# A change to a kernel

A Trainium2 kernel in raw Bass. Each change is traced through the code before it is run; then its result is given, and at the end why.

## The inputs

From the reference program:

~~~python
kernel_name = 'mk_metaformer_d1_conv_nchw512_r4_e4b340'
~~~

The reference program's inputs, by name, type and shape:

~~~text
x: float32 [16, 128, 32, 32]
L0_conv_Wq: float32 [8, 128, 16]
L0_conv_Wk: float32 [8, 128, 16]
L0_conv_Wv: float32 [8, 128, 16]
L0_conv_Wproj: float32 [128, 128]
L0_conv_bproj: float32 [128]
L0_ffn_w_gating: float32 [128, 16]
L0_ffn_w1: float32 [16, 128, 512]
L0_ffn_w2: float32 [16, 512, 128]
~~~

## The kernel

This version passes the check below. Parts that the changes do not touch are left out, as marked.

~~~python
from contextlib import ExitStack
import concourse.bass as bass
from concourse import mybir
FP32 = mybir.dt.float32
BF16 = mybir.dt.bfloat16
I32 = mybir.dt.int32
ALU = mybir.AluOpType
ACT = mybir.ActivationFunctionType
AX = mybir.AxisListType
P = 128
B, C, T = 16, 128, 1024
H, D = 8, 16
HG = 4
G = H // HG
TB = T // P
HALF = T // 2
SCALE = 1.0 / float(D) ** 0.5
LN1_EPS, LN2_EPS = 1e-6, 1e-5
STAGES = G * 2
UNITS = TB * HG
SLOTS = STAGES * UNITS
# ... lines 22 to 24 left out
ALL_STAGES = B * STAGES
Q_PART = (0, 0, 1, 1, 0, 2)
K_PART = (0, 1, 0, 1, 2, 0)
STACK = 16 * len(Q_PART)
MPARTS = 2
MROWS = MPARTS * HG
# ... lines 31 to 42 left out
def wait(eng, sem, value):
    if isinstance(value, int) and value <= 0:
        return
    eng.wait_ge(sem, value)
# ... lines 47 to 52 left out
def metaformer(nc, x, wq, wk, wv, wproj, bproj, wgate, w1, w2, out):
    ctx = ExitStack()
    with ctx:
# ... lines 56 to 64 left out
        arena_a = sb("arena_a", [P, PRING * HALF])
# ... lines 66 to 69 left out
        arena_b = sb("arena_b", [P, 2 * G * HG * T], BF16)
        stacks = arena_b[:, :].rearrange("p (o g h t) -> p o g h t", o=2, g=G, h=HG)
        qs, ks = stacks[:, 0], stacks[:, 1]
# ... lines 73 to 97 left out
        qk_f = sb("qk_f", [P, 2, HALF])
        v_st = sb("v_st", [P, TB, H, D])
        v_pad = sb("v_pad", [P, TB, H, 32])
        o_t = sb("o_t", [P, HALF // 32, 32])
        o_n = sb("o_n", [P, HALF // 32, 32])
        o_rec = sb("o_rec", [P, HALF // 32])
        m_red = sb("m_red", [P, 2, UNITS])
        m_neg = sb("m_neg", [P, 2, HG * HG])
        m_rest = sb("m_rest", [P, HG * HG])
        m_parts = sb("m_parts", [P, HG, MPARTS, HG], BF16)
        m_row = sb("m_row", [P, HALF], BF16)
# ... lines 109 to 119 left out
        before = counts[:, 0:TB * 3 * E].rearrange("p (j m e) -> p j m e", j=TB, m=3)
# ... lines 121 to 152 left out
        banks = ctx.enter_context(nc.psum_tensor("banks", [P, 8, HALF], FP32))
# ... lines 154 to 181 left out
        m_loaded = sem("m_loaded")
# ... lines 183 to 197 left out
        lg_taken = sem("lg_taken")
        gate_shifted = sem("gate_shifted")
        gate_exp = sem("gate_exp")
        route_a = sem("route_a")
# ... lines 202 to 215 left out
        w2_loaded = sem("w2_loaded")
        blk_loaded = [sem(f"blk_loaded{s}") for s in range(XR)]
        blk_tr = sem("blk_tr")
        blk_tr_copied = sem("blk_tr_copied")
        w1_copied = sem("w1_copied")
        w2_copied = sem("w2_copied")
        hid_psum = sem("hid_psum")
        hid_done = sem("hid_done")
        y_psum = sem("y_psum")
        dest_copied = sem("dest_copied")
        y_scaled = sem("y_scaled")
        y_stored = [sem(f"y_stored{s}") for s in range(XR)]
        y_loaded = [sem(f"y_loaded{s}") for s in range(2)]
        y_summed = sem("y_summed")
        yt_psum = sem("yt_psum")
        out_ready = sem("out_ready")
        out_stored = [sem(f"out_stored{s}") for s in range(2)]
        gp_passed = sem("gp_passed")
        sp_passed = sem("sp_passed")
        dve_passed = sem("dve_passed")
        SETUP = 27
        WEIGHTS = (2 + 1 + H + 1 + 1) * 16
        END_BLOCKS = BLOCKS - 1
        block = ctx.enter_context(nc.Block())
        @block.sync
        def _(sp):
            def load_x(b):
                wait_apart(sp, sp_passed, xt_psum, 2 * b)
                sp.dma_start(x_in[:, :], x_v[b] if isinstance(b, int) else x_v[bass.ds(b, 1)].rearrange(
                    "a c t -> (a c) t")).then_inc(x_loaded, 16)
            def load_res(b):
                wait_apart(sp, sp_passed, x1_stored, 16 * b)
                wait_apart(sp, sp_passed, lg_psum, b)
                wait_apart(sp, sp_passed, tt_psum, 2 * b)
                sp.dma_start(res[:, :], x_v[b] if isinstance(b, int) else x_v[bass.ds(b, 1)].rearrange(
                    "a c t -> (a c) t")).then_inc(res_loaded, 16)
            def stack(b, g):
                wait_apart(sp, sp_passed, qk_parts, 20 * (b + 1))
                wait_apart(sp, sp_passed, scores_ready, SLOTS * (b - 1) + 2 * UNITS * (g + 1))
                for o, part in ((0, Q_PART), (1, K_PART)):
                    for r, level in enumerate(part):
                        sp.dma_start(stacks[16 * r:16 * r + 16, o, g, :, :],
                                     parts[64 * g:64 * g + 64, o, level, :]).then_inc(stacked[g], 16)
# ... lines 259 to 267 stand in the diff
                    "p a t -> p (a t)")
                sp.dma_start(dst, x1[:, :]).then_inc(x1_stored, 16)
            for o, w in ((0, wq), (1, wk)):
                sp.dma_start(wq_in[:, o], w.rearrange("h c d -> c h d")).then_inc(weights_in, 16)
            sp.dma_start(x_in[:, :], x_v[0]).then_inc(x_loaded, 16)
            sp.dma_start(wv_sb[:, :, :], wv.rearrange("h c d -> c h d")).then_inc(weights_in, 16)
            sp.dma_start(bias[:, :], bproj.rearrange("(a c) -> a c", a=1).to_broadcast([P, C])).then_inc(weights_in, 16)
            sp.dma_start(wg_sb[:, :], wgate).then_inc(weights_in, 16)
            sp.wait_ge(setup, SETUP)
            for h in range(H):
                q = 32 * (h % HG)
                sp.dma_start(wp_sb[q:q + D, h // HG, :], wproj[h * D:(h + 1) * D, :]).then_inc(weights_in, 16)
            stack(0, 0)
            load_x(1)
            load_m(0, 0)
            def batch(b, first, last):
                stack(b, 1)
                if not first:
                    store_x1(b - 1)
                load_m(b, 1)
                if not last:
                    wait_apart(sp, sp_passed, xt_psum, 2 * (b + 2))
                    if not (isinstance(b, int) and b + 2 >= B):
                        load_x(b + 2)
                load_m(b, 2)
                if not last:
                    stack(b + 1, 0)
                load_res(b)
                load_m(b, 3)
                if not last:
                    load_m(b, 4)
            batch(0, True, False)
            with sp.Fori(1, B - 2) as b:
                batch(b, False, False)
            batch(B - 2, False, False)
            batch(B - 1, False, True)
            sp.wait_ge(pv_done, 32 * B)
            sp.dma_start(w1_all, w1.rearrange("e d h -> d e h")).then_inc(w1_loaded, 16)
            sp.dma_start(w2_all, w2.rearrange("e (c p) d -> p e c d", p=P)).then_inc(w2_loaded, 16)
            store_x1(B - 1)
            sp.wait_ge(tab_steps, TAB_STEPS)
            for n in range(2):
                sp.dma_start(table_dram[n].rearrange("(p c) -> p c", p=P), blk_i[:, n, :]).then_inc(tab_out, 16)
# ... lines 311 to 352 left out
        def _(gp):
# ... lines 354 to 379 left out
            for g in range(G):
                gp.wait_ge(setup, n)
                step(nc.gpsimd.memset(ks[STACK:STACK + MROWS, g, :, :], 0.0))
                for part in range(MPARTS):
                    eye(ks, ks[STACK:STACK + MROWS, g, :, :], [[-1, HG], [0, T]], 1, -HG * part, ALU.not_equal, 1.0)
# ... lines 385 to 408 left out
            def split_qk(b, i):
                o, half = i // 2, i % 2
                cols = slice(half * HALF, (half + 1) * HALF)
# ... lines 412 to 425 left out
            def place_v(b, g):
                wait_apart(gp, gp_passed, v_copied, 2 * (b + 1))
                wait_apart(gp, gp_passed, pv_done, 32 * b - 32 + 16 * (g + 1))
                nc.gpsimd.tensor_scalar(v_pad[:, :, HG * g:HG * g + HG, 0:D], v_st[:, :, HG * g:HG * g + HG, :],
                                        1.0, 0.0, ALU.mult, ALU.add).then_inc(v_placed, 1)
            def split_m(b, s):
                k = STAGES * b + s
                neg = m_neg[:, s % 2, :].rearrange("p (t h) -> p t h", t=HG)
                rest = m_rest[:, :].rearrange("p (t h) -> p t h", t=HG)
# ... lines 435 to 442 left out
            def add_bias(b):
                wait_apart(gp, gp_passed, res_loaded, 16 * (b + 1))
                r3 = res[:, :].rearrange("p (j c) -> p j c", j=TB)
                nc.gpsimd.tensor_tensor(out=r3, in0=r3, in1=bias[:, :].unsqueeze(1).to_broadcast([P, TB, C]),
# ... lines 447 to 493 left out
                batch(b, False, False)
            batch(B - 1, False, True)
            add_bias(B - 1)
            normalise_tokens(B - 1)
            scatter(B - 1, 0)
            scatter(B - 1, 1)
            gp.wait_ge(pads_ready, 1)
            gp.dma_start(sorted_rows[E * REG:E * REG + P, :], pad_row[:, :]).then_inc(pads_written, 16)
            for e in range(E):
                nc.gpsimd.indirect_dma_start(
                    out=sorted_rows[:, :], out_offset=bass.IndirectOffsetOnAxis(ap=pad_place[:, e:e + 1], axis=0),
                    in_=pad_row[:, :], in_offset=None).then_inc(pads_written, 16)
            def scatter_y(r, s):
                wait_apart(gp, gp_passed, y_scaled, XR * r + s + 1)
                wait_apart(gp, gp_passed, dest_copied, XR * r + s + 1)
                nc.gpsimd.indirect_dma_start(
                    out=expert_out[:, :], out_offset=bass.IndirectOffsetOnAxis(ap=blk_dest[:, s:s + 1], axis=0),
                    in_=blk_y[:, s, :], in_offset=None, bounds_check=2 * B * T - 1,
                    oob_is_err=False).then_inc(y_stored[s], 16)
            with gp.Fori(0, BLOCKS // XR) as r:
                for s in range(XR):
                    scatter_y(r, s)
        @block.scalar
        def _(act):
            def exp_unit(b, u):
                wait(act, scores_ready, SLOTS * b + u + 1)
                if u % 4 == 0:
                    wait(act, pv_done, 32 * b + (u - PRING) // 4 + 1)
                nc.scalar.activation(probs[:, u % PRING, :], ps_score[:, u % RING, :], ACT.Exp,
                                     scale=SCALE).then_inc(exp_done, 1)
            def copy_xt(b, half):
                wait(act, xt_psum, 2 * b + half + 1)
                wait(act, v_psum, 2 * b)
                nc.scalar.activation(xt[:, 4 * half:4 * half + 4, :],
                                     misc[:, :].rearrange("p (j c) -> p j c", j=4), ACT.Copy).then_inc(xt_copied, 1)
            def copy_qk(b, i):
                wait(act, qk_psum, 4 * b + i + 1)
                wait(act, qk_parts, 20 * b + 5 * (i - 1))
                nc.scalar.activation(qk_f[:, i % 2, :], misc[:, :], ACT.Copy).then_inc(qk_copied, 1)
            def copy_v(b, half):
                wait(act, v_psum, 2 * b + half + 1)
                wait(act, v_placed, 2 * b)
                nc.scalar.activation(v_st[:, 4 * half:4 * half + 4, :, :].rearrange("p j h d -> p j (h d)"),
                                     misc[:, :].rearrange("p (j n) -> p j n", j=4), ACT.Copy).then_inc(v_copied, 1)
# ... lines 538 to 544 stand in the diff
                wait(act, tt_psum, 2 * b + half + 1)
                wait(act, rows_normed, TB * b)
                nc.scalar.activation(tok[:, 4 * half:4 * half + 4, :],
                                     misc[:, :].rearrange("p (j c) -> p j c", j=4), ACT.Copy).then_inc(tok_copied, 1)
            def gate_exponentials(b):
                wait(act, gate_shifted, b + 1)
                nc.scalar.activation(tmp[:, :, :], gat[:, :, :], ACT.Exp).then_inc(gate_exp, 1)
            def copy_rows(b):
                wait(act, rows_normed, TB * (b + 1))
                wait(act, scattered, 256 * b)
                nc.scalar.activation(rows[:, 1, :, 0:C], rows[:, 0, :, 0:C], ACT.Copy).then_inc(rows_copied, 1)
            copy_xt(0, 0)
            copy_xt(0, 1)
            for i in range(4):
                copy_qk(0, i)
            copy_v(0, 0)
            copy_v(0, 1)
            copy_m(0, 0)
            def batch(b, first, last):
                for u in range(SLOTS):
                    exp_unit(b, u)
                    if not last:
                        if u == 2:
# ... lines 568 to 574 stand in the diff
                        if u == 42:
                            copy_qk(b + 1, 2)
                        if u == 46:
                            copy_qk(b + 1, 3)
                        if u == 50:
                            copy_v(b + 1, 0)
                        if u == 54:
                            copy_v(b + 1, 1)
                    if not first:
                        if u == 30:
                            copy_tokens(b - 1, 0)
                        if u == 34:
                            copy_tokens(b - 1, 1)
                        if u == 64:
# ... lines 589 to 595 stand in the diff
                batch(b, False, False)
            batch(B - 1, False, True)
            copy_tokens(B - 1, 0)
            copy_tokens(B - 1, 1)
            copy_rows(B - 1)
            gate_exponentials(B - 1)
            def copy_block(r, s):
                i = XR * r + s
                wait(act, blk_tr, i + 1)
                wait(act, hid_psum, i - 1)
                nc.scalar.activation(blk_xt[:, s % 2, :], ps_xt[:, s % 2, 0:P], ACT.Copy).then_inc(blk_tr_copied, 1)
            def block_relu(r, s):
                i = XR * r + s
                wait(act, hid_psum, i + 1)
                wait(act, y_psum, i - 1)
                nc.scalar.activation(hid[:, s % 2, :], ps_h[:, s % 2, :], ACT.Relu).then_inc(hid_done, 1)
            copy_block(0, 0)
            for s in range(XR):
                copy_block(0, s + 1)
                block_relu(0, s)
            with act.Fori(1, BLOCKS // XR - 1) as r:
                for s in range(XR):
                    copy_block(r, s + 1)
                    block_relu(r, s)
            for s in range(XR):
                if s < XR - 1:
                    copy_block(BLOCKS // XR - 1, s + 1)
                block_relu(BLOCKS // XR - 1, s)
        @block.vector
        def _(dve):
            dve.wait_ge(setup, SETUP)
            at_i = 0
            for dst, num in ((e_rev[:, :, :].rearrange("p j e -> p (j e)"), TB * E), (reg_base[:, :], E),
                             (dest_f[:, :, :].rearrange("p j k -> p (j k)"), TB * 2), (part_no[:, :], 1),
                             (blk_no[:, :], 3)):
                nc.vector.tensor_copy(dst, iota_i[:, at_i:at_i + num]).then_inc(setup_v, 1)
                at_i += num
            nc.vector.tensor_copy(base[:, :], iota_i[:, TB * E:TB * E + E]).then_inc(setup_v, 1)
            dve.wait_ge(weights_in, WEIGHTS)
            for o in range(2):
                nc.vector.tensor_copy(wq_r[:, o, :].rearrange("c (g d h) -> c g d h", g=G, d=D),
                                      wq_in[:, o].rearrange("c (g h) d -> c g d h", g=G)).then_inc(setup_v, 1)
            dve.wait_ge(wg_mean, 1)
# ... lines 639 to 642 left out
            def take_max(b, m):
                s, u = m // UNITS, m % UNITS
# ... lines 645 to 647 left out
            def row_maxima(b, s):
                k = STAGES * b + s
                wait(dve, max_taken, UNITS * (k + 1))
                wait(dve, m_split, 3 * (k - 1))
                nc.vector.tensor_reduce(out=m_neg[:, s % 2, :],
                                        in_=m_red[:, s % 2, :].rearrange("p (n s) -> p n s", s=2),
                                        axis=AX.X, op=ALU.max, negate=True).then_inc(m_ready, 1)
            def divide(b, s, step):
                k = STAGES * b + s
                g, half = s % STAGES // 2, s % 2
                wait(dve, norm_steps, 4 * k + step)
                if step == 0:
                    wait(dve, pv_done, 8 * (k + 1))
                    nc.vector.transpose(o_t[:, :, :].rearrange("p n d -> p (n d)"), ps_pv[:, :]).then_inc(norm_steps, 1)
                if step == 1:
                    nc.vector.reciprocal(o_rec[:, :], o_t[:, :, D]).then_inc(norm_steps, 1)
                if step == 2:
                    nc.vector.tensor_tensor(out=o_n[:, :, 0:D], in0=o_t[:, :, 0:D],
                                            in1=o_rec[:, :].unsqueeze(2).to_broadcast([P, HALF // 32, D]),
                                            op=ALU.mult).then_inc(norm_steps, 1)
                if step == 3:
                    wait(dve, pj_psum, 2 * b if s >= 0 else 2 * (b - 1))
                    nc.vector.transpose(att[:, g, half * HALF:(half + 1) * HALF],
                                        o_n[:, :, :].rearrange("p n d -> p (n d)")).then_inc(norm_steps, 1)
            def norm_stats(b, which, copied, done, half):
                src = xt if which == 0 else tok
                wait(dve, copied, 2 * b + half + 1)
                for j in range(4 * half, 4 * half + 4):
                    nc.vector.bn_stats(stats[:, which, j, :], src[:, j, :]).then_inc(done, 1)
                if half:
                    wait_apart(dve, dve_passed, done, 16 * b + TB)
                    for j in range(TB):
                        nc.vector.bn_aggr(mean_var[:, which, j, :], stats[:, which, j:j + 1, :]).then_inc(done, 1)
            def add_residual(b, half):
                cols = slice(half * HALF, (half + 1) * HALF)
                wait(dve, pj_psum, 2 * b + half + 1)
                wait(dve, res_ready, b + 1)
                nc.vector.tensor_tensor(out=x1[:, cols], in0=misc[:, :], in1=res[:, cols],
                                        op=ALU.add).then_inc(x1_ready, 1)
            def wide(t, n=E):
                return t.unsqueeze(2).to_broadcast([P, TB, n])
            def choose(b):
                count = [0]
# ... lines 691 to 696 stand in the diff
                wait(dve, ln2_scale, 3 * (b + 1))
                nc.vector.tensor_tensor(out=gat[:, :, :], in0=misc[:, 0:TB * E].rearrange("p (j e) -> p j e", j=TB),
# ... lines 699 to 744 stand in the diff
                m1, m2, m2s = (masks[:, :, i, :] for i in range(3))
                wait(dve, cs_psum, b + 1)
# ... lines 747 to 773 stand in the diff
                nc.vector.tensor_copy(place[:, :, :], small[:, 8:10, :]).then_inc(routed, 1)
                wait(dve, dest_next, b + 1)
                assert count[0] == ROUTE_B, count
            for half in range(2):
                norm_stats(0, 0, xt_copied, ln1_stats, half)
            for m in range(LEAD):
                take_max(0, m)
                if m == UNITS:
                    row_maxima(0, 0)
            def batch(b, first, last):
                for u in range(SLOTS):
                    m = u + LEAD
                    if not (last and m >= SLOTS):
                        take_max(b, m)
                    if m % UNITS == 0 and not (last and m > SLOTS):
                        row_maxima(b, m // UNITS - 1)
                    if 4 <= u % UNITS < 8 and not (first and u < UNITS):
                        divide(b, u // UNITS - 1, u % UNITS - 4)
                    if not last:
                        if u == 3:
                            norm_stats(b + 1, 0, xt_copied, ln1_stats, 0)
                        if u == 8:
                            norm_stats(b + 1, 0, xt_copied, ln1_stats, 1)
                    if not first:
                        if u == 13:
                            add_residual(b - 1, 0)
                        if u == 17:
                            add_residual(b - 1, 1)
                        if u == 31:
                            norm_stats(b - 1, 1, tok_copied, ln2_stats, 0)
                        if u == 35:
# ... lines 805 to 814 stand in the diff
            batch(B - 1, False, True)
            for step in range(4):
                divide(B, -1, step)
            add_residual(B - 1, 0)
            add_residual(B - 1, 1)
# ... lines 820 to 827 stand in the diff
                nonlocal tabs
                tabs += 1
                inst.then_inc(tab_steps, 1)
                dve.wait_ge(tab_steps, tabs)
            rows_n, blocks_n, ends = (blk_f[:, i, 0:E] for i in range(3))
            le = blk_f[:, 3, :].rearrange("p (c e) -> p c e", c=3)
            lb = blk_f[:, 4, :].rearrange("p (c e) -> p c e", c=3)
            e_of, before_of, row_of = (blk_f[:, 5, 3 * i:3 * i + 3] for i in range(3))
            def three(t):
                return t.unsqueeze(1).to_broadcast([P, 3, E])
            tab(nc.vector.tensor_tensor(out=rows_n, in0=base[:, :], in1=reg_base[:, :], op=ALU.subtract))
            tab(nc.vector.tensor_scalar(blk_n[:, :], rows_n, float(P - 1), None, ALU.add))
            tab(nc.vector.tensor_single_scalar(blk_n[:, :], blk_n[:, :], 7, op=ALU.logical_shift_right))
            tab(nc.vector.tensor_copy(blocks_n, blk_n[:, :]))
            tab(nc.vector.tensor_tensor_scan(out=ends, data0=ones_e[:, :], data1=blocks_n, initial=0.0,
                                             op0=ALU.mult, op1=ALU.add))
            tab(nc.vector.tensor_tensor(out=le, in0=three(ends), in1=blk_no[:, :].unsqueeze(2).to_broadcast([P, 3, E]),
                                        op=ALU.is_le))
            tab(nc.vector.tensor_reduce(out=e_of, in_=le, axis=AX.X, op=ALU.add))
            tab(nc.vector.tensor_tensor(out=lb, in0=le, in1=three(blocks_n), op=ALU.mult))
            tab(nc.vector.tensor_reduce(out=before_of, in_=lb, axis=AX.X, op=ALU.add))
            tab(nc.vector.tensor_tensor(out=row_of, in0=blk_no[:, :], in1=before_of, op=ALU.subtract))
            tab(nc.vector.tensor_scalar(row_of, row_of, float(P), None, ALU.mult))
            tab(nc.vector.tensor_scalar(before_of, e_of, float(REG), None, ALU.mult))
            tab(nc.vector.tensor_tensor(out=row_of, in0=row_of, in1=before_of, op=ALU.add))
            tab(nc.vector.tensor_scalar(blk_i[:, 1, :], row_of, float(E * REG), None, ALU.min))
            tab(nc.vector.tensor_scalar(blk_i[:, 0, :], e_of, float(E - 1), None, ALU.min))
            assert tabs == TAB_STEPS, tabs
            dve.wait_ge(tab_in, 16)
            dve.wait_ge(w1_loaded, 16)
            dve.wait_ge(w2_loaded, 16)
            dve.wait_ge(pj_psum, 2 * B)
            e_regs = [dve.alloc_register(f"expert{s}") for s in range(XR)]
            def experts_of(i):
                dve.reg_load(e_regs, table[0:1, 0, i:i + XR] if isinstance(i, int) else table[0:1, 0, bass.ds(i, XR)])
                return [dve.snap(reg, min_val=0, max_val=E - 1) for reg in e_regs]
            def copy_weights(i, s, e):
                wait(dve, hid_psum, i - 1)
                nc.vector.tensor_copy(w1_blk[:, s % 2, :], w1_all[:, bass.ds(e, 1), :].rearrange(
                    "p a h -> p (a h)")).then_inc(w1_copied, 1)
                wait(dve, y_psum, i - 1)
                nc.vector.tensor_copy(w2_blk[:, s % 2, :], w2_all[:, bass.ds(e, 1), :, :].rearrange(
                    "p a c d -> p (a c d)")).then_inc(w2_copied, 1)
# ... lines 871 to 894 left out
            def add_x1(r, s):
                b = 2 * r + s
                wait(dve, out_stored[s], 16 * r)
                for half in range(2):
                    cols = slice(half * HALF, (half + 1) * HALF)
# ... lines 900 to 919 left out
        def _(pe):
# ... lines 921 to 923 left out
                    pe.wait_ge(*freed[0])
                freed[0] = (sem_, value)
            def transpose_x(b, half):
                misc_free(xt_copied, 2 * b + half + 1)
                wait(pe, x_loaded, 16 * (b + 1))
                for j in range(4):
                    last = nc.tensor.transpose(misc[:, j * P:(j + 1) * P],
                                               x_in[:, (4 * half + j) * P:(4 * half + j + 1) * P], ident[:, :])
                last.then_inc(xt_psum, 1)
            def project_qk(b, i):
                o, half = i // 2, i % 2
                misc_free(qk_copied, 4 * b + i + 1)
                wait(pe, xt_normed, TB * (b + 1))
                nc.tensor.matmul(misc[:, :], wq_r[:, o, :], xt[:, 4 * half:4 * half + 4, :], start=True,
                                 stop=True).then_inc(qk_psum, 1)
            def project_v(b, half):
                misc_free(v_copied, 2 * b + half + 1)
                for j in range(4):
                    last = nc.tensor.matmul(misc[:, j * P:(j + 1) * P], xt[:, 4 * half + j, :], wv_sb[:, :, :],
                                            start=True, stop=True)
                last.then_inc(v_psum, 1)
            def max_unit(b, m):
                s, u = m // UNITS, m % UNITS
                bb = b + s // STAGES
                g, half = s % STAGES // 2, s % 2
                h, t, kh = u // 8, u // 2 % 4, u % 2
                if u == 0 and half == 0:
                    wait(pe, stacked[g], 192 * (bb + 1))
                wait(pe, max_taken, SLOTS * b + ring_free(m))
                nc.tensor.matmul(ps_max[:, m % SLOTS % RING, :], qs[0:STACK, g, h, half * HALF + t * P:half * HALF + (t + 1) * P],
                                 ks[0:STACK, g, h, kh * HALF:(kh + 1) * HALF], start=True,
                                 stop=True).then_inc(max_ready, 1)
            def rows_of_maxima(b, s):
                k = STAGES * b + s
                misc_free(m_copied, k + 1)
                wait(pe, m_split, 3 * (k + 1))
                for t in range(4):
                    last = nc.tensor.matmul(misc[STACK:STACK + MROWS, t * P:(t + 1) * P],
                                            m_parts[:, t, :, :].rearrange("p a h -> p (a h)"), ident_b[:, :],
                                            start=True, stop=True)
                last.then_inc(m_psum, 1)
            def score_unit(b, u):
                s = u // UNITS
# ... lines 967 to 973 stand in the diff
                                 stop=True).then_inc(scores_ready, 1)
            def weigh(b, n, part):
                s, i = n // 8, n % 8
                g = s % STAGES // 2
                bb = b + s // STAGES
                if part == 0:
                    if i == 0:
                        wait(pe, norm_steps, 4 * (STAGES * b + s - 1) + 1)
                        wait(pe, v_placed, 2 * bb + g + 1)
                    wait(pe, exp_done, SLOTS * b + 4 * n + 4)
                cols = slice(part * HALF // 2, (part + 1) * HALF // 2)
                for h in range(HG):
                    last = nc.tensor.matmul(ps_pv[32 * h:32 * h + 32, cols], v_pad[:, i, HG * g + h, :],
                                            probs[:, (4 * n + h) % PRING, cols], start=(i == 0 and part == 0),
                                            stop=(i == TB - 1), skip_group_check=True)
                if part:
                    last.then_inc(pv_done, 1)
            def project_out(b, half):
                misc_free(x1_ready, 2 * b + half + 1)
                wait(pe, norm_steps, 16 * (b + 1))
                for j in range(4):
                    for g in range(G):
                        last = nc.tensor.matmul(misc[:, j * P:(j + 1) * P],
                                                att[:, g, (4 * half + j) * P:(4 * half + j + 1) * P],
                                                wp_sb[:, g, :], start=(g == 0), stop=(g == G - 1))
                last.then_inc(pj_psum, 1)
            def transpose_tokens(b, half):
                misc_free(tok_copied, 2 * b + half + 1)
                wait(pe, x1_ready, 2 * b + half + 1)
                for j in range(4):
                    last = nc.tensor.transpose(misc[:, j * P:(j + 1) * P],
                                               x1[:, (4 * half + j) * P:(4 * half + j + 1) * P], ident[:, :])
                last.then_inc(tt_psum, 1)
            def logits(b):
                misc_free(lg_taken, b + 1)
                for j in range(TB):
                    last = nc.tensor.matmul(misc[:, j * E:(j + 1) * E], x1[:, j * P:(j + 1) * P], wg_c[:, :],
                                            start=True, stop=True)
                last.then_inc(lg_psum, 1)
            def count_tokens(b):
                w = 3 * E
                misc_free(cs_taken, b + 1)
                wait(pe, masks_ready, b + 1)
# ... lines 1017 to 1032 left out
            project_v(0, 0)
            project_v(0, 1)
            for m in range(LEAD):
                max_unit(0, m)
                if m == 37:
                    rows_of_maxima(0, 0)
            def batch(b, first, last):
                freed[0] = (m_copied, STAGES * b + 1)
                for u in range(SLOTS):
                    if u % 2 == 0:
                        if not (last and u + LEAD >= SLOTS):
                            max_unit(b, u + LEAD)
                        score_unit(b, u)
                    else:
                        score_unit(b, u)
                        if not (last and u + LEAD >= SLOTS):
                            max_unit(b, u + LEAD)
                        if not (first and u < 4):
                            weigh(b, u // 4 - 1, u % 4 // 2)
                    if not last:
                        if u == 1:
                            transpose_x(b + 1, 0)
                        if u == 5:
                            transpose_x(b + 1, 1)
                        if u == 21:
                            project_qk(b + 1, 0)
                        if u == 37:
                            project_qk(b + 1, 1)
                        if u == 41:
                            project_qk(b + 1, 2)
                        if u == 45:
                            project_qk(b + 1, 3)
                        if u == 49:
                            project_v(b + 1, 0)
                        if u == 53:
                            project_v(b + 1, 1)
                    if not first:
                        if u == 13:
                            project_out(b - 1, 0)
                        if u == 17:
                            project_out(b - 1, 1)
                        if u == 29:
                            transpose_tokens(b - 1, 0)
                        if u == 33:
# ... lines 1077 to 1085 stand in the diff
            with pe.Fori(1, B - 1) as b:
                batch(b, False, False)
            nc.disable_value_cache = False
            batch(B - 1, False, True)
            weigh(B, -1, 0)
            weigh(B, -1, 1)
            project_out(B - 1, 0)
            project_out(B - 1, 1)
            transpose_tokens(B - 1, 0)
            transpose_tokens(B - 1, 1)
            logits(B - 1)
            count_tokens(B - 1)
            def transpose_block(r, s):
                i = XR * r + s
                wait(pe, blk_loaded[s % XR], 16 * (r + s // XR + 1))
                wait(pe, blk_tr_copied, i - 1)
                nc.tensor.transpose(ps_xt[:, s % 2, 0:P], blk_in[:, s % XR, 0:C], ident[:, :]).then_inc(blk_tr, 1)
            def hidden(r, s):
                i = XR * r + s
                wait(pe, blk_tr_copied, i + 1)
                wait(pe, w1_copied, i + 1)
                wait(pe, hid_done, i - 1)
                for c in range(HC):
                    last = nc.tensor.matmul(ps_h[:, s % 2, c * P:(c + 1) * P], w1_blk[:, s % 2, c * P:(c + 1) * P],
                                            blk_xt[:, s % 2, :], start=True, stop=True)
                last.then_inc(hid_psum, 1)
            def outputs(i, s):
                wait(pe, hid_done, i + 1)
                wait(pe, w2_copied, i + 1)
                wait(pe, y_scaled, i - 1)
                for c in range(HC):
                    last = nc.tensor.matmul(ps_o[:, s % 2, 0:P], hid[:, s % 2, c * P:(c + 1) * P],
                                            w2_blk[:, s % 2, c * P:(c + 1) * P], start=(c == 0), stop=(c == HC - 1))
                last.then_inc(y_psum, 1)
            def block_steps(r, s, first, last):
                if not last:
                    transpose_block(r, s + 1)
                hidden(r, s)
                if not first:
                    outputs(XR * r + s - 1, s - 1)
            pe.wait_ge(cs_taken, B)
            transpose_block(0, 0)
            for s in range(XR):
                block_steps(0, s, s == 0, False)
# ... lines 1130 to 1171 left out
~~~

## The check

Each version is built for the chip and then run in the instruction-level simulator with its race detector on. The run must end, and the outputs must be finite and agree with the reference within bounds. A version can fail by a data race, a semaphore race, a deadlock, NaN or inf, wrong values, a read of memory that it has not written, or a refusal by the build. The simulator fills memory that was never written with NaN and refuses most reads of bytes that still belong to an earlier tile.

## Change 1, to the kernel above

~~~diff
--- before.py
+++ after.py
@@ -259,9 +259,9 @@
             def load_m(b, s):
                 g, half = s % STAGES // 2, s % 2
                 wait_apart(sp, sp_passed, m_copied, STAGES * b + s + 1)
-                for h in range(HG):
-                    sp.dma_start(qs[STACK:STACK + MROWS, g, h, half * HALF:(half + 1) * HALF],
-                                 m_row[STACK:STACK + MROWS, :]).then_inc(m_loaded, 16)
+                sp.dma_start(qs[STACK:STACK + MROWS, g, :, half * HALF:(half + 1) * HALF],
+                             m_row[STACK:STACK + MROWS, :].unsqueeze(1).to_broadcast([MROWS, HG, HALF])).then_inc(
+                    m_loaded, 16)
             def store_x1(b):
                 wait_apart(sp, sp_passed, x1_ready, 2 * (b + 1))
                 dst = x1_all[:, b, :] if isinstance(b, int) else x1_all[:, bass.ds(b, 1), :].rearrange(
@@ -538,7 +538,7 @@
             def copy_m(b, s):
                 k = STAGES * b + s
                 wait(act, m_psum, k + 1)
-                wait(act, m_loaded, 64 * k)
+                wait(act, m_loaded, 16 * k)
                 nc.scalar.activation(m_row[STACK:STACK + MROWS, :], misc[STACK:STACK + MROWS, :],
                                      ACT.Copy).then_inc(m_copied, 1)
             def copy_tokens(b, half):
@@ -568,7 +568,7 @@
                             copy_xt(b + 1, 0)
                         if u == 6:
                             copy_xt(b + 1, 1)
-                        if u == 22:
+                        if u == 21:
                             copy_qk(b + 1, 0)
                         if u == 38:
                             copy_qk(b + 1, 1)
@@ -589,7 +589,7 @@
                             copy_rows(b - 1)
                         if u == 72:
                             gate_exponentials(b - 1)
-                    if u % UNITS == 26 and not (last and u > 96):
+                    if u % UNITS == 24 and not (last and u > 96):
                         copy_m(b, u // UNITS + 1)
             batch(0, True, False)
             with act.Fori(1, B - 1) as b:
@@ -691,6 +691,7 @@
                 def step(inst):
                     inst.then_inc(route_a, 1)
                     count[0] += 1
+                def after():
                     wait(dve, route_a, ROUTE_A * b + count[0])
                 m1, m2, m2s = (masks[:, :, i, :] for i in range(3))
                 wait(dve, lg_psum, b + 1)
@@ -699,46 +700,83 @@
                                         in1=wide(rstd[:, 1, :]), op=ALU.mult).then_inc(lg_taken, 1)
                 wait(dve, lg_taken, b + 1)
                 step(nc.vector.tensor_reduce(out=small[:, 0, :], in_=gat[:, :, :], axis=AX.X, op=ALU.max))
+                after()
                 nc.vector.tensor_tensor(out=gat[:, :, :], in0=gat[:, :, :], in1=wide(small[:, 0, :]),
                                         op=ALU.subtract).then_inc(gate_shifted, 1)
-            def choose2(b):
+            def choose_experts(b):
                 count = [1]
                 def step(inst):
                     inst.then_inc(route_a, 1)
                     count[0] += 1
+                def after():
                     wait(dve, route_a, ROUTE_A * b + count[0])
                 m1, m2, m2s = (masks[:, :, i, :] for i in range(3))
                 wait(dve, gate_exp, b + 1)
                 step(nc.vector.tensor_reduce(out=small[:, 1, :], in_=tmp[:, :, :], axis=AX.X, op=ALU.add))
+                yield
+                after()
                 step(nc.vector.reciprocal(small[:, 2, :], small[:, 1, :]))
+                yield
+                after()
                 step(nc.vector.tensor_tensor(out=gat[:, :, :], in0=tmp[:, :, :], in1=wide(small[:, 2, :]), op=ALU.mult))
+                yield
+                after()
                 for i, mask in ((0, m1), (1, m2)):
                     step(nc.vector.tensor_reduce(out=small[:, 3 + i, :], in_=gat[:, :, :], axis=AX.X, op=ALU.max))
+                    yield
+                    after()
                     step(nc.vector.tensor_tensor(out=tmp[:, :, :], in0=gat[:, :, :], in1=wide(small[:, 3 + i, :]),
                                                  op=ALU.is_ge))
+                    yield
+                    after()
                     step(nc.vector.tensor_tensor(out=tmp[:, :, :], in0=tmp[:, :, :], in1=e_rev[:, :, :], op=ALU.mult))
+                    yield
+                    after()
                     step(nc.vector.tensor_reduce(out=small[:, 5, :], in_=tmp[:, :, :], axis=AX.X, op=ALU.max))
+                    yield
+                    after()
                     step(nc.vector.tensor_tensor(out=mask, in0=tmp[:, :, :], in1=wide(small[:, 5, :]),
                                                  op=ALU.is_equal))
+                    yield
+                    after()
                     if i == 0:
                         step(nc.vector.tensor_scalar(tmp[:, :, :], mask, -1.0, 1.0, ALU.mult, ALU.add))
+                        yield
+                        after()
                         step(nc.vector.tensor_tensor(out=gat[:, :, :], in0=gat[:, :, :], in1=tmp[:, :, :],
                                                      op=ALU.mult))
+                        yield
+                        after()
                 step(nc.vector.tensor_copy(m2s, m2))
+                yield
+                after()
                 step(nc.vector.tensor_tensor(out=small[:, 6, :], in0=m1[:, :, 0], in1=m2[:, :, 0], op=ALU.mult))
+                yield
+                after()
                 step(nc.vector.tensor_tensor(out=m2s[:, :, 0], in0=m2[:, :, 0], in1=small[:, 6, :], op=ALU.subtract))
+                yield
+                after()
                 step(nc.vector.tensor_tensor(out=m2s[:, :, 1], in0=m2[:, :, 1], in1=small[:, 6, :], op=ALU.add))
+                yield
+                after()
                 nc.vector.tensor_copy(masks_b[:, :, :], masks[:, :, :, :].rearrange(
                     "p j m e -> p j (m e)")).then_inc(masks_ready, 1)
                 step(nc.vector.tensor_tensor(out=small[:, 7, :], in0=small[:, 3, :], in1=small[:, 4, :], op=ALU.add))
+                yield
+                after()
                 step(nc.vector.tensor_scalar(small[:, 7, :], small[:, 7, :], GATE_EPS, None, ALU.add))
+                yield
+                after()
                 step(nc.vector.reciprocal(small[:, 7, :], small[:, 7, :]))
+                yield
+                after()
                 assert count[0] == ROUTE_A, count
             def place_rows(b):
                 count = [0]
                 def step(inst):
                     inst.then_inc(route_b, 1)
                     count[0] += 1
+                def after():
                     wait(dve, route_b, ROUTE_B * b + count[0])
                 def over(t):
                     return t.unsqueeze(1).to_broadcast([P, TB, E])
@@ -747,27 +785,53 @@
                 nc.vector.tensor_copy(counts[:, :], misc[:, 0:TB * 3 * E + 3 * E]).then_inc(cs_taken, 1)
                 wait(dve, cs_taken, b + 1)
                 step(nc.vector.tensor_tensor(out=tmp[:, :, :], in0=before[:, :, 0, :], in1=m1, op=ALU.mult))
+                yield
+                after()
                 step(nc.vector.tensor_reduce(out=small[:, 8, :], in_=tmp[:, :, :], axis=AX.X, op=ALU.add))
+                yield
+                after()
                 step(nc.vector.tensor_scalar(kept_n[:, :], totals[:, 0, :], float(CAP), None, ALU.min))
+                yield
+                after()
                 step(nc.vector.tensor_tensor(out=tmp2[:, :, :], in0=before[:, :, 1, :], in1=over(kept_n[:, :]),
                                              op=ALU.add))
+                yield
+                after()
                 step(nc.vector.tensor_tensor(out=tmp2[:, :, :], in0=tmp2[:, :, :], in1=m2, op=ALU.mult))
+                yield
+                after()
                 step(nc.vector.tensor_reduce(out=small[:, 9, :], in_=tmp2[:, :, :], axis=AX.X, op=ALU.add))
+                yield
+                after()
                 wait(dve, scattered, 256 * b)
                 for k in range(2):
                     step(nc.vector.tensor_scalar(small[:, 8 + k, :], small[:, 8 + k, :], float(CAP), None, ALU.is_lt))
+                    yield
+                    after()
                     step(nc.vector.tensor_tensor(out=small[:, 10 + k, :], in0=small[:, 3 + k, :], in1=small[:, 7, :],
                                                  op=ALU.mult))
+                    yield
+                    after()
                     nc.vector.tensor_tensor(out=rows[:, k, :, C + 1], in0=small[:, 10 + k, :],
                                             in1=small[:, 8 + k, :], op=ALU.mult).then_inc(routed_parts, 1)
                     nc.vector.tensor_copy(rows_i[:, k, :, C], dest_f[:, :, k]).then_inc(routed_parts, 1)
                 step(nc.vector.tensor_tensor(out=base2[:, :], in0=base[:, :], in1=totals[:, 0, :], op=ALU.add))
+                yield
+                after()
                 for k, mask, start in ((0, m1, base), (1, m2s, base2)):
                     step(nc.vector.tensor_tensor(out=tmp[:, :, :], in0=before[:, :, 2 * k, :], in1=over(start[:, :]),
                                                  op=ALU.add))
+                    yield
+                    after()
                     step(nc.vector.tensor_tensor(out=tmp[:, :, :], in0=tmp[:, :, :], in1=mask, op=ALU.mult))
+                    yield
+                    after()
                     step(nc.vector.tensor_reduce(out=small[:, 8 + k, :], in_=tmp[:, :, :], axis=AX.X, op=ALU.add))
+                    yield
+                    after()
                 step(nc.vector.tensor_tensor(out=base[:, :], in0=base2[:, :], in1=totals[:, 2, :], op=ALU.add))
+                yield
+                after()
                 wait(dve, routed_parts, 4 * (b + 1))
                 nc.vector.tensor_scalar(dest_f[:, :, :], dest_f[:, :, :], float(T), None,
                                         ALU.add).then_inc(dest_next, 1)
@@ -805,10 +869,12 @@
                             norm_stats(b - 1, 1, tok_copied, ln2_stats, 1)
                         if u == 66:
                             choose(b - 1)
-                        if u == 76:
-                            choose2(b - 1)
-                        if u == 97:
-                            place_rows(b - 1)
+                        if u == 74:
+                            routing = choose_experts(b - 1)
+                        if u == 98:
+                            routing = place_rows(b - 1)
+                        if u >= 74:
+                            next(routing, None)
             batch(0, True, False)
             with dve.Fori(1, B - 1) as b:
                 batch(b, False, False)
@@ -820,8 +886,10 @@
             norm_stats(B - 1, 1, tok_copied, ln2_stats, 0)
             norm_stats(B - 1, 1, tok_copied, ln2_stats, 1)
             choose(B - 1)
-            choose2(B - 1)
-            place_rows(B - 1)
+            for _ in choose_experts(B - 1):
+                pass
+            for _ in place_rows(B - 1):
+                pass
             nc.vector.tensor_scalar(pad_place[:, :], base[:, :], part_no[:, 0:1], None, ALU.add).then_inc(pads_ready, 1)
             tabs = 0
             def tab(inst):
@@ -967,7 +1035,7 @@
                 g, half = s // 2, s % 2
                 i, h = u % UNITS // HG, u % HG
                 if u % UNITS == 0:
-                    wait(pe, m_loaded, 64 * (STAGES * b + s + 1))
+                    wait(pe, m_loaded, 16 * (STAGES * b + s + 1))
                 wait(pe, exp_done, SLOTS * b + ring_free(u))
                 nc.tensor.matmul(ps_score[:, u % RING, :], ks[0:STACK + MROWS, g, h, i * P:(i + 1) * P],
                                  qs[0:STACK + MROWS, g, h, half * HALF:(half + 1) * HALF], start=True,
@@ -1077,9 +1145,9 @@
                             transpose_tokens(b - 1, 1)
                         if u == 65:
                             logits(b - 1)
-                        if u == 96:
+                        if u == 97:
                             count_tokens(b - 1)
-                    if u % UNITS == 25 and not (last and u > 96):
+                    if u % UNITS == 23 and not (last and u > 96):
                         rows_of_maxima(b, u // UNITS + 1)
             batch(0, True, False)
             nc.disable_value_cache = True
~~~

### Trace

1. Hunks in order.
 - `load_m`: four DMAs into `qs` rows 96 to 103 become one, with a broadcast source; `m_loaded` rises 16 per stage instead of 64.
 - `copy_m`: waits `16 * k`.
 - ACT: `copy_qk(b + 1, 0)` moves from u 22 to 21, `copy_m` from u%32 26 to 24.
 - DVE: `step` loses its wait, which becomes `after()`. `choose2` and `place_rows` become generators, and `choose_experts` replaces `choose2`. They touch `small`, `tmp`, `gat`, `masks`, `counts`, `base`, `route_a`, `route_b`.
 - DVE driver: starts at u 74 and 98, with one `next` per u from 74. The tail drains both generators.
 - `score_unit`: waits `16 * (STAGES * b + s + 1)`.
 - PE: `count_tokens` moves from 96 to 97, `rows_of_maxima` from u%32 25 to 23.

2. Is the new DMA legal? STACK is 16*6 = 96 and MROWS is 8. The destination `qs[96:104, g, :, half * HALF:...]` is [8, 4, 512] BF16. Its partitions come from dim 0, and the later dims stay in the row. The source is [8, 512] with a zero-step middle dim of 4, also BF16. The Trainium skill's DMA page says a source may repeat, while a destination must name each element once; the four h blocks are distinct. The innermost run is contiguous, so the DMA needs about 4 descriptors per partition. Nothing is casting, so the SP queue is allowed. It closes.

3. Do the `m_loaded` counts agree? For k = 0, `copy_m` waits for 0, `load_m(0,0)` brings 16, and `score_unit` at u=0, b=0 waits for 16. For b=1, s=2, k=6: `copy_m` waits 96 (loads 0 to 5) and the score waits 112 (loads 0 to 6). The last, k=63, waits 1024, and 64 loads are issued (0,0 plus four per batch, three in the last). Can two loads in flight mix their partial increments? `load_m` k+1 waits `m_copied` k+2, and that copy waited `16 * (k + 1)`, so load k has landed. No printed wait keeps a 64.

4. Does the load overwrite `qs` rows still read? `load_m(b,4)` writes g=0, half=0, last read by scores u=0..31 of batch b. It waits for the copy at ACT u=120, and ACT has already passed `scores_ready` for unit 120. PE order and that wait cover the reads. For s=1 the old readers belong to batch b-1. It holds.

5. Do the generators finish before they are replaced? `choose_experts` yields 3 times, then 7 for i=0, 5 for i=1, then 4, then 3: 22 yields, so 23 calls. Calls at u=74..97 number 24, and the end falls at u=96. `count` goes 1 to 23, the same number of steps as before. `place_rows` yields 6 + 4 + 1 + 6 + 1 = 18, so 19 calls, from u=98 to u=116, inside 127. `routed` is incremented at u=116. In the first batch, `routing` is neither made nor used, because both lines lie under `if not first`.

6. Is each read-after-write still waited for? By the skill's VectorE page the drain does not make a same-engine read-after-write safe, and a semaphore wait does. Every `step` in the generators is followed by `yield` and then `after()`, which waits for the full count before the next instruction; `choose` calls `after()` directly. `masks_b` is copied after the `after()` of the `m2s[:, :, 1]` step. `rows[:, k, :, C + 1]` follows the `after()` of the small[10+k] step. The copy to `place` is after the final ones, with its neighbours unchanged.
 What runs in between? `take_max`, `row_maxima` and `divide` work on `m_red`, `m_neg`, `o_t`, `o_n`, `att`. None touches `small`, `tmp`, `gat` or `masks`. Within a batch ACT writes `tmp` only at u=72, after `gate_shifted`, and the previous `place_rows` ended at u=116 of the batch before.

7. Does the routing order deadlock? DVE u=74 waits `gate_exp` from ACT u=72, and that needs score 72 only. `masks_ready` comes in call 20, u=93. PE `count_tokens` at u=97 waits for it, and frees `misc` through `m_copied` of ACT u=88. DVE u=98 first does `take_max(b, 98 + LEAD)`, which needs PE u=98, after `count_tokens`; then it waits `cs_psum`, already issued. `misc` is next written at PE u=119 behind `cs_taken`, from DVE u=98. No cycle.

8. Does `copy_qk` at u=21 block ACT too early? PE u=21 runs score 21, a max unit, `weigh(b, 4, 0)` needing `exp_done` 20, then `project_qk`. ACT has finished exp 0..21 before the copy, and exp 22 needs PE u=22 anyway. No cycle.

9. `rows_of_maxima` at u=23: the previous `misc` user is `project_qk` at 21, freed by ACT at u=21. At 55 it is `project_v` at 53, copied at ACT 54; at 87 it is `logits` at 65; at 119 `count_tokens`. ACT at 24, 56, 88, 120 comes after each. Every user of the single bank is thus ordered.

10. Are the maxima ready at 23? Stage 1 needs `max_taken` 64, and DVE reaches `row_maxima` only after `take_max(64)`. PE has issued max units through 23 + LEAD, so LEAD must be at least 41; the old place 25 needed 39. LEAD is on a left-out line. The prologue has `if m == 37: rows_of_maxima(0, 0)` inside `range(LEAD)`, so LEAD is at least 38. That call sits 5 units past UNITS = 32. If the old u=25 kept the same distance, 25 + LEAD = 69 and LEAD = 44, putting `row_maxima` at DVE u=20. This is a likelihood, not a proof. Only 39 or 40 would make PE wait on its own later max unit.

11. Does the Pool queue order stand? Its batch body is left out. The later `routed` (u=116) precedes PE u=119, so a scatter placed before `split_m(b, 4)` still finishes its wait. A scatter before `split_m(b, 3)` would already have hung the passing version, where PE stopped at u=89 and routing came at u=97. `place_v(b+1, 0)` needs `pv_done` at u=67, before 87 and after both 55 and 57, so moving by two crosses nothing printed.

12. Weighing: no printed line gives a race, a lost step or a wrong count. The riskiest new access is the broadcast write of `qs`, closed by `wait(pe, m_loaded, 16 * (STAGES * b + s + 1))`. The remaining risk is a deadlock if LEAD is 39 or 40. The forecast is a pass.

Verdict before the run: it passes the check (chance of passing: 86 in 100).

### Result

The version passed the check.

## Why change 1 passed

A near version failed with a data race:

~~~text
RaceCondition: Single-core race (core 0)
READ(sb_small) without proper synchronization with prior op WRITE(sb_small) which is DVE instruction #344, but this READ is only synchronized with DVE instructions through #343.
Prior Instruction I-3701 : DVE TensorReduce wait:S[lg_taken]>=R[DVE_DVE___fori_3284_i_snap_3287] out=[dt.float32@sb_small_set:[[96, 128], [1, 8]]] in=[dt.float32@sb_gat_set:[[128, 128], [16, 8], [1, 16]]] op=AluOpType.max axis=AxisListType.X  update:S[route_a]++1
[cut]
~~~

From that version to this one:

~~~diff
--- before.py
+++ after.py
@@ -701,4 +701,5 @@
                 wait(dve, lg_taken, b + 1)
                 step(nc.vector.tensor_reduce(out=small[:, 0, :], in_=gat[:, :, :], axis=AX.X, op=ALU.max))
+                after()
                 nc.vector.tensor_tensor(out=gat[:, :, :], in0=gat[:, :, :], in1=wide(small[:, 0, :]),
                                         op=ALU.subtract).then_inc(gate_shifted, 1)
~~~

The change takes the wait out of `step` and moves it into `after()`, so a dependent pair that the wait in `step` ordered is now ordered only where `after()`, another covering wait or an explicit drain stands between its two instructions. The easiest place to lose it is `choose`, which is no generator and has no `yield` / `after()` pattern to repeat. There the max reduction writes `small[:, 0, :]` and the next instruction reads `wide(small[:, 0, :])`. Here `after()` stands between them and waits for `route_a` at `ROUTE_A * b + count[0]`, with `count[0]` at 1.

The near version lacks only that call. Its message names the writer: DVE instruction #344, the max reduction from `sb_gat` into `sb_small`, which increments `route_a`. A later read is "only synchronized with DVE instructions through #343". The reader's line is cut; it is likely the `op=ALU.subtract` instruction. In the kernel before the change, the wait inside `step` protected this pair.

The deciding rule comes from the Trainium skill's VectorE page: the drain does not make a same-engine read-after-write safe, and a semaphore wait does. The message applies that rule. This pair was not run on a chip.

In the generators every `step` is followed by `yield` and `after()`. `choose_experts` ends at u=96, before `place_rows` is created at u=98, and that ends at u=116, so no step is dropped.

The trace in hindsight. The forecast was right. Step 6 decided it: "`choose` calls `after()` directly", the very line whose absence raced in the near version. Step 5 supports it; the recount gives 22 yields and 23 calls, then 18 yields and 19 calls. One detail of step 7 is false: it says that `gate_exp` from ACT u=72 "needs score 72 only", but `gate_exponentials` also has `wait(act, gate_shifted, b + 1)`, which `choose` signals at DVE u=66, and `exp_unit` at u=72 also waits for `pv_done`. `gate_shifted` comes before DVE u=74, so the step's conclusion of no cycle stands.

Step 10 rested on `LEAD`, whose line is left out; the guess of 44 stays unproved, but the pass rules out the feared deadlock at 39 or 40. Step 11 rested on the left-out Pool batch body; the pass shows that its order causes no hang in the simulator.

To carry over. When a wait is taken out of a helper that issues Vector instructions, go through every caller and check that a semaphore wait or an explicit drain still stands between each dependent pair, such as a write and the next read of it, including in callers that do not follow the new pattern.
